# A change to a kernel

A Trainium2 kernel in raw Bass. Each change is traced through the code before it is run; then its result is given, and at the end why.

## The inputs

From the reference program:

~~~python
kernel_name = 'mk_seq_postln_d1_jaxref_r8_8a362b'
~~~

The reference program's inputs, by name, type and shape:

~~~text
L0_attn_x: float32 [16, 512, 128]
L0_attn_Wq: float32 [128, 128]
L0_attn_bq: float32 [128]
L0_attn_Wk: float32 [128, 128]
L0_attn_bk: float32 [128]
L0_attn_Wv: float32 [128, 128]
L0_attn_bv: float32 [128]
L0_attn_Wo: float32 [128, 128]
L0_attn_bo: float32 [128]
L0_attn_Wks: float32 [128]
L0_attn_bks: float32 []
L0_ffn_gate_w: float32 [8, 128]
L0_ffn_w1: float32 [8, 128, 128]
L0_ffn_w2: float32 [8, 128, 128]
L0_ffn_w3: float32 [8, 128, 128]
L0_ffn_w1s: float32 [1, 128, 128]
L0_ffn_w2s: float32 [1, 128, 128]
L0_ffn_w3s: float32 [1, 128, 128]
~~~

## The kernel

This version passes the check below. Parts that the changes do not touch are left out, as marked.

~~~python
from contextlib import ExitStack
import numpy as np
import concourse.bass as bass
from concourse import mybir
ALU = mybir.AluOpType
ACT = mybir.ActivationFunctionType
F32 = mybir.dt.float32
BF16 = mybir.dt.bfloat16
F32R = mybir.dt.float32r
AX_X = mybir.AxisListType.X
P = 128
B, T, C = 16, 512, 128
HEADS = 16
HS = C // HEADS
KEEP = 64
QB = 64
NBLK = T // QB
NCAND = NBLK - 1
EXPERTS = 8
NE = EXPERTS + 1
HIDDEN = 128
TILES = T // P
SCALE = 1.0 / HS ** 0.5
EPS = 1e-5
MASKED = -1e30
KVS = 2 * C + 1
PAIRS = HEADS // 2
GRP = 4
SHARED = EXPERTS
ORDER = [SHARED] + list(range(EXPERTS))
CONST_PARTS = [("ident", P), ("seen", P), ("future", P), ("future0", P), ("before", P),
# ... lines 32 to 48 left out
def post_ln_layer(nc, x, x_t, wq_t, bq, w_kvs, b_kvs, wo_t, bo, gate_t, w1, w3, w2, consts, out):
    gate_dram = nc.dram_tensor("gate_dram", (2, EXPERTS, T), F32, kind="Internal").ap()
    with ExitStack() as ctx:
        def sb(name, shape, dt=F32):
            return ctx.enter_context(nc.sbuf_tensor(name, shape, dt))
        def bank(name):
            return ctx.enter_context(nc.psum_tensor(name, [P, 512], F32))
        def sem(name):
            return ctx.enter_context(nc.semaphore(name))
        n_const = sum(w for _, w in CONST_PARTS)
        table = sb("table", [P, n_const])
        at, tables = 0, {}
# ... lines 61 to 100 left out
        z1 = sb("z1", [P, TILES, C])
        stats = sb("stats", [P, TILES, 6])
        mv = sb("mv", [P, TILES, 2])
# ... lines 104 to 109 left out
        x1t = sb("x1t", [P, 2, T])
        lmax = sb("lmax", [P, TILES])
        lsub = sb("lsub", [P, TILES, EXPERTS])
        lexp = sb("lexp", [P, TILES, EXPERTS])
        lsum = sb("lsum", [P, TILES])
        linv = sb("linv", [P, TILES])
        score = sb("score", [P, TILES, EXPERTS])
        better = sb("better", [P, TILES, EXPERTS, EXPERTS])
        equal = sb("equal", [P, TILES, EXPERTS, EXPERTS])
        rank8 = sb("rank8", [P, TILES, EXPERTS])
# ... lines 120 to 128 left out
        z2 = sb("z2", [P, TILES, C])
        w_in = gate_b[:].rearrange("p e t -> p (e t)")[:, 0:2 * NE * HIDDEN].rearrange(
            "p (w e h) -> p w e h", w=2, e=NE)
        stats2 = sb("stats2", [P, TILES, 6])
        mv2 = sb("mv2", [P, TILES, 2])
        rstd2 = sb("rstd2", [P, TILES])
        y_sb = sb("y_sb", [P, 2, TILES, C])
# ... lines 136 to 138 left out
        bank_o = bank("bank_o")
        bank_m = bank("bank_m")
        bank_g = bank("bank_g")
        bank_u = bank("bank_u")
# ... lines 143 to 163 left out
        y_done = sem("y_done")
        x1t_done = sem("x1t_done")
        logit_done = sem("logit_done")
        gatet_done = sem("gatet_done")
# ... lines 168 to 173 left out
        exp_done = sem("exp_done")
        x1t_ready = sem("x1t_ready")
        lexp_ready = sem("lexp_ready")
        gate_rows_ready = sem("gate_rows_ready")
# ... lines 178 to 187 left out
        attn_ready = sem("attn_ready")
        z1_ready = sem("z1_ready")
        stats_done = sem("stats_done")
        mv_ready = sem("mv_ready")
        x1_ready = sem("x1_ready")
        gate_step = sem("gate_step")
        lsub_ready = sem("lsub_ready")
        gate_ready = sem("gate_ready")
        gated_done = sem("gated_done")
        hid_ready = sem("hid_ready")
        z2_ready = sem("z2_ready")
        stats2_done = sem("stats2_done")
        mv2_ready = sem("mv2_ready")
        waited = sem("waited")
        y_ready = sem("y_ready")
# ... lines 203 to 209 left out
        N_WEIGHTS = 12
        N_MASKED = 2 * NBLK
        PART = NBLK // 2
        QBD_DMAS = 2 * HEADS
        def wait(eng, s, count):
            if not (isinstance(count, int) and count <= 0):
                eng.wait_ge(s, count)
        class Seq:
            def __init__(self, n, half, d=0):
                self.n, self.half = n + (half + d) // 2, (half + d) % 2
                self.b = 2 * self.n + self.half
        LOOP_FROM, LOOP_TO = 2, B - 2
        def steps(eng, step):
            def peeled(b):
                step(b // 2, b % 2, lambda d: 0 <= b + d < B)
            for b in range(LOOP_FROM):
                peeled(b)
            with eng.Fori(0, (LOOP_TO - LOOP_FROM) // 2) as i:
                for half in range(2):
                    step(i + LOOP_FROM // 2, half, lambda d: True)
            for b in range(LOOP_TO, B + 2):
                peeled(b)
        block = ctx.enter_context(nc.Block())
        @block.sync
        def _(sp):
            loads = [(table[:], consts), (wq_sb[:], wq_t), (bq_sb[:], bq), (wkvs_sb[:], w_kvs),
                     (bias_all[:], b_kvs.to_broadcast([P, KVS])),
                     (bias_new[KEEP:P, :], b_kvs.to_broadcast([P - KEEP, KVS])),
                     (wo_sb[:], wo_t), (bo_sb[:], bo.to_broadcast([P, C])), (gate_w[:], gate_t),
                     (w_in[:, 0], w1), (w_in[:, 1], w3), (w2_sb[:], w2)]
            def load_xt(s):
                sp.dma_start(xt_sb[:, s.half, :], x_t[s.b]).then_inc(xt_in[s.half], 16)
            def load_xn(s):
                sp.dma_start(xn_sb[:, s.half, :, :],
                             x[s.b].rearrange("(t p) c -> p t c", p=P)).then_inc(xn_in[s.half], 16)
            def hold(s, count):
                wait(sp, s, count)
                sp.sem_inc(waited, 1)
            def spread_queries(s, part):
                blocks = slice(part * PART, (part + 1) * PART)
                for src, dst in ((q_sb, qbd), (qb_sb, qbd_bf)):
                    for h in range(HEADS):
                        rows = slice(h * HS, (h + 1) * HS)
                        sp.dma_start(dst[rows, blocks, h, :],
                                     src[rows, s.half, :].rearrange("p (k q) -> p k q", q=QB)[:, blocks, :]
                                     ).then_inc(qbd_in[part], 16)
# ... lines 256 to 264 left out
            def step(n, half, has):
                now, nxt, prev, prev2 = Seq(n, half), Seq(n, half, 1), Seq(n, half, -1), Seq(n, half, -2)
                if has(0):
                    hold(b_done, N_MASKED * now.b)
                    spread_queries(now, 1)
                if has(1):
                    hold(kv_done, NCAND * now.b)
                    load_xt(nxt)
                    hold(z1_ready, TILES * now.b)
                    load_xn(nxt)
                    hold(q_ready, nxt.b + 1)
                    hold(b_done, N_MASKED * now.b + NBLK)
                    spread_queries(nxt, 0)
                if has(-2):
                    hold(y_ready, prev2.b + 1)
                    sp.dma_start(out[prev2.b].rearrange("(t p) c -> p t c", p=P),
                                 y_sb[:, prev2.half, :, :]).then_inc(y_out[prev2.half], 16)
            steps(sp, step)
            for half in range(2):
                sp.wait_ge(y_out[half], 16 * (B // 2) + 16)
        @block.gpsimd
        def _(pool):
# ... lines 287 to 293 left out
            def scale_x(s, n):
                if n == 1:
                    pool.wait_ge(gate_in, 16 * s.b + 16)
                    wait(pool, x_lo_ready, NE * s.b)
                else:
                    pool.wait_ge(x_lo_ready, NE * s.b + n)
                pool.tensor_tensor(xe[:], x1t[:, s.half, :], gate_b[:, ORDER[n], :], ALU.mult).then_inc(xe_ready, 1)
            def split_x(s, n):
                src = x1t[:, s.half, :] if n == 0 else xe[:]
                half_ = (s.half + n) % 2
                pool.wait_ge(x_hi_ready, NE * s.b + n + 1)
                pool.tensor_tensor(x_lo[:, half_, :], src, x_hi[:, half_, :], ALU.subtract).then_inc(x_lo_ready, 1)
            def gates_to_dram(s):
                pool.wait_ge(gate_rows_ready, s.b + 1)
                pool.sem_inc(waited, 1)
                pool.dma_start(gate_dram[s.half], gate_rows[:]).then_inc(gate_out, 16)
            def gates_to_all(s):
                pool.wait_ge(gate_out, 16 * s.b + 16)
                wait(pool, xe_ready, EXPERTS * s.b)
                pool.sem_inc(waited, 1)
                pool.dma_start(gate_b[:].rearrange("p e t -> p (e t)"),
                               gate_dram[s.half].rearrange("e t -> (e t)").partition_broadcast(P)
                               ).then_inc(gate_in, 16)
            def step(n, half, has):
                now, prev, prev2 = Seq(n, half), Seq(n, half, -1), Seq(n, half, -2)
                for k in range(NBLK):
                    if k < 5 and has(-2):
                        scale_x(prev2, k + 3)
                        split_x(prev2, k + 3)
                    if k == 0 and has(0):
                        pool.wait_ge(xn_in[now.half], 16 * now.n + 16)
                        pool.tensor_tensor(xn_sb[:, now.half], xn_sb[:, now.half],
                                           bo_sb[:].unsqueeze(1).to_broadcast([P, TILES, C]),
                                           ALU.add).then_inc(res_ready, 1)
                    if k == 2 and has(-1):
                        pool.wait_ge(mv_ready, prev.b + 1)
                        pool.tensor_tensor(var[:], mv[:, :, 1], eps[:], ALU.add).then_inc(var_done, 1)
                        pool.wait_ge(var_done, prev.b + 1)
                        pool.tensor_tensor(rstd[:], var[:], minus_half[:], ALU.pow).then_inc(rstd_ready, 1)
                    if k == 4 and has(-2):
                        scale_x(prev2, 8)
                        split_x(prev2, 8)
                    if k == 5 and has(-1):
                        gates_to_dram(prev)
                        split_x(prev, 0)
                        gates_to_all(prev)
                    if k == 6 and has(-1):
                        scale_x(prev, 1)
                        split_x(prev, 1)
                    if k == 6 and has(-2):
                        pool.wait_ge(mv2_ready, prev2.b + 1)
                        pool.tensor_tensor(var2[:], mv2[:, :, 1], eps[:], ALU.add).then_inc(var2_done, 1)
                        pool.wait_ge(var2_done, prev2.b + 1)
                        pool.tensor_tensor(rstd2[:], var2[:], minus_half[:], ALU.pow).then_inc(rstd2_ready, 1)
                    if k == 7 and has(-1):
                        scale_x(prev, 2)
                        split_x(prev, 2)
            steps(pool, step)
        @block.tensor
        def _(pe):
            def mm(out_, lhs, rhs, start=True, stop=True):
                return pe.matmul(out_, lhs, rhs, start=start, stop=stop, skip_group_check=True)
            m_reader = [None]
            def use_bank_m(reader, count_after):
                if m_reader[0]:
                    pe.wait_ge(*m_reader[0])
                m_reader[0] = (reader, count_after)
            def queries(s):
                pe.wait_ge(xt_in[s.half], 16 * s.n + 16)
                use_bank_m(q_ready, s.b + 1)
                mm(bank_m[:], wq_sb[:], xt_sb[:, s.half, :]).then_inc(q_done, 1)
            def project(s, c):
                wait(pe, mask_ready, NCAND * s.b + c - 1)
                if c == 1:
                    mm(bank_kv[:, 0:KVS], xt_sb[:, s.half, 0:P], wkvs_sb[:]).then_inc(kv_done, 1)
                    return
                mm(bank_kv[KEEP:P, 0:KVS], xt_sb[:, s.half, QB * c:QB * (c + 1)], wkvs_sb[:])
                pe.wait_ge(perm_ready, (NCAND - 1) * s.b + c - 1)
                mm(bank_kv[0:KEEP, 0:KVS], perm[:], kvs[:, c - 2, :]).then_inc(kv_done, 1)
            def turn(s, c):
                pe.wait_ge(kvs_ready, NCAND * s.b + c)
                pe.transpose(bank_kv[:, 3 * P:4 * P], kvs[:, c - 1, 2 * C:KVS].to_broadcast([P, P]), ident)
                use_bank_m(kt_ready, NCAND * s.b + c)
                pe.transpose(bank_m[:, 0:P], kvs[:, c - 1, 0:C], ident).then_inc(tp_done, 1)
            def count(s, c):
                pe.wait_ge(beats_ready, NCAND * s.b + c)
                mm(bank_kv[:, 3 * P:4 * P], seen_bf[:], beats[:], stop=False)
                mm(bank_kv[:, 3 * P:4 * P], ident_bf[:], future_bf[:], start=False).then_inc(count_done, 1)
            def logits_a(s, k, g):
                c = max(k, 1) - 1
                if k % PART == 0 and g == 0:
                    pe.wait_ge(qbd_in[k // PART], QBD_DMAS * 16 * (s.b + 1))
                if k == 0 and g == 0:
                    pe.wait_ge(kt_ready, NCAND * s.b + 1)
                if k > 0 and g == 0:
                    pe.wait_ge(mask_ready, NCAND * s.b + k)
                    pe.wait_ge(kt_ready, NCAND * s.b + k)
                wait(pe, max_ready, N_MASKED * s.b + 2 * k + g)
                mm(bank_a[:], ident_bf[:], mask[:, k, :].unsqueeze(1).to_broadcast([P, 4, P]), stop=False)
                for p in range(4):
                    last = mm(bank_a[:, p * P:(p + 1) * P],
                              qbd_bf[:, k, 8 * g + 2 * p:8 * g + 2 * p + 2, :].rearrange("p h q -> p (h q)"),
                              kt_bf[:, c, :], start=False, stop=p == 3)
                last.then_inc(a_done, 1)
            def logits_b(s, k, g):
                c = max(k, 1) - 1
                wait(pe, exp_done, N_MASKED * s.b + 2 * k + g)
                mm(bank_b[:], kt[:, c, :], qbd[:, k, 8 * g:8 * g + 8, :].rearrange("p h q -> p (h q)"),
                   stop=False)
                mm(bank_b[:], mask[:, k, :], ident_bf[:].unsqueeze(1).to_broadcast([P, 4, P]),
                   start=False, stop=False)
                pe.wait_ge(max_ready, N_MASKED * s.b + 2 * k + g + 1)
                for p in range(4):
                    last = mm(bank_b[:, p * P:(p + 1) * P],
                              rowmax[:, k % 2, 4 * g + p:4 * g + p + 1].to_broadcast([P, P]),
                              negid_bf[:], start=False, stop=p == 3)
                last.then_inc(b_done, 1)
            def values(s, k):
                c = max(k, 1) - 1
                wait(pe, attn_ready, NBLK * s.b + k)
                pe.wait_ge(vals_ready, NCAND * s.b + c + 1)
                pe.wait_ge(exp_done, N_MASKED * s.b + 2 * k + 2)
                if k == 0:
                    pe.wait_ge(weighted, s.b + 1)
                for col in range(2):
                    for pair in range(2):
                        for g in range(GRP):
                            rows = slice(32 * g, 32 * g + 32)
                            lhs = ones_pair[:, pair, :] if col else vals[:, c, pair, rows]
                            h = 4 * g + 2 * pair
                            last = mm(bank_o[rows, P * col:P * (col + 1)], lhs,
                                      probs[:, k % 2, h:h + 2, :].rearrange("p h q -> p (h q)"),
                                      start=col == 0 and pair == 0, stop=pair == 1)
                last.then_inc(o_done, 1)
            def project_out(s, j):
                pe.wait_ge(attn_ready, NBLK * s.b + 2 * j + 2)
                use_bank_m(z1_ready, TILES * s.b + j + 1)
                for h in range(2):
                    last = mm(bank_m[:, 0:C], attn[:, h].rearrange("p k q -> p (k q)"), wo2[:, h, :],
                              start=h == 0, stop=h == 1)
                last.then_inc(y_done, 1)
            def turn_x1(s):
                pe.wait_ge(x1_ready, s.b + 1)
                use_bank_m(x1t_ready, s.b + 1)
                for t in range(TILES):
                    last = pe.transpose(bank_m[:, t * P:(t + 1) * P], x1[:, s.half, t, :], ident)
                last.then_inc(x1t_done, 1)
            def gate_logits(s):
                pe.wait_ge(x1t_ready, s.b + 1)
                use_bank_m(lsub_ready, s.b + 1)
                for t in range(TILES):
                    last = mm(bank_m[:, EXPERTS * t:EXPERTS * (t + 1)], x1t[:, s.half, t * P:(t + 1) * P], gate_w[:])
                last.then_inc(logit_done, 1)
            def turn_gates(s):
                pe.wait_ge(gate_ready, s.b + 1)
                use_bank_m(gate_rows_ready, s.b + 1)
                for t in range(TILES):
                    last = pe.transpose(bank_m[0:EXPERTS, t * P:(t + 1) * P], gate[:, t, :], ident)
                last.then_inc(gatet_done, 1)
            def up(s, n):
                e = ORDER[n]
                wait(pe, hid_ready, NE * s.b + n)
                pe.wait_ge(x_lo_ready, NE * s.b + n + 1)
                if isinstance(s.b, int) and s.b == 0 and n == 0:
                    pe.wait_ge(w_lo_ready, 1)
                hi, lo = x_hi[:, (s.half + n) % 2, :], x_lo[:, (s.half + n) % 2, :]
                for w, (bank_, done) in enumerate(((bank_g, g_done), (bank_u, u_done))):
                    mm(bank_[:], w_hi[:, w, e, :], hi, stop=False)
                    mm(bank_[:], w_hi[:, w, e, :], lo, start=False, stop=False)
                    mm(bank_[:], w_lo[:, w, e, :], hi, start=False).then_inc(done, 1)
            def down(s, n):
                e = ORDER[n]
                pe.wait_ge(hid_ready, NE * s.b + n + 1)
                if n == 0:
                    wait(pe, z2_ready, s.b)
                for t in range(TILES):
                    last = mm(bank_f[:, t * C:(t + 1) * C], hid[:, (s.half + n) % 2, t * P:(t + 1) * P], w2_sb[:, e, :],
                              start=n == 0 and t == 0, stop=n == NE - 1)
                if n == NE - 1:
                    last.then_inc(ffn_done, 1)
            pe.wait_ge(weights_in, 16 * N_WEIGHTS)
            pe.wait_ge(tables_ready, 1)
            queries(Seq(0, 0))
            project(Seq(0, 0), 1)
            turn(Seq(0, 0), 1)
            def step(n, half, has):
                now, nxt, prev, prev2 = Seq(n, half), Seq(n, half, 1), Seq(n, half, -1), Seq(n, half, -2)
                if has(0):
                    m_reader[0] = (kt_ready, NCAND * now.b + 1)
                for k in range(NBLK):
                    if has(0):
                        logits_a(now, k, 0)
                    if k < 6 and has(-2):
                        up(prev2, k + 2)
                    if k >= 6 and has(-1):
                        up(prev, k - 6)
                    if has(0):
                        logits_a(now, k, 1)
                    if k == 4 and has(-1):
                        gate_logits(prev)
                    if k == 5 and has(-1):
                        turn_gates(prev)
                    if has(0) and k > 0:
                        logits_b(now, k - 1, 0)
                    if has(-1) and k == 0:
                        logits_b(prev, NBLK - 1, 0)
                    if has(0) and k < NCAND:
                        count(now, k + 1)
                    if k < 6 and has(-2):
                        down(prev2, k + 1)
                    if k == 6 and has(-2):
                        down(prev2, 8)
                    if k == 7 and has(-1):
                        down(prev, 0)
                    if has(0) and k > 0:
                        logits_b(now, k - 1, 1)
                    if has(-1) and k == 0:
                        logits_b(prev, NBLK - 1, 1)
                    if has(0) and k + 2 <= NCAND:
                        project(now, k + 2)
                    if has(1) and k == NBLK - 1:
                        project(nxt, 1)
                    if k in (4, 6) and has(0):
                        project_out(now, k // 2 - 2)
                    if k in (0, 2) and has(-1):
                        project_out(prev, k // 2 + 2)
                    if k == 5 and has(-2):
                        up(prev2, 8)
                        down(prev2, 7)
                    if k >= 2 and has(0):
                        values(now, k - 2)
                    if k < 2 and has(-1):
                        values(prev, NBLK - 2 + k)
                    if has(0) and k + 2 <= NCAND:
                        turn(now, k + 2)
                    if has(1) and k == NBLK - 1:
                        turn(nxt, 1)
                    if k == 3 and has(-1):
                        turn_x1(prev)
                    if k == 4 and has(1):
                        queries(nxt)
            steps(pe, step)
        @block.scalar
        def _(act):
            act.wait_ge(weights_in, 16 * N_WEIGHTS)
            def queries(s):
                act.wait_ge(q_done, s.b + 1)
                act.activation(q_sb[:, s.half, :], bank_m[:], ACT.Identity, bias=bq_sb[:])
                act.activation(qb_sb[:, s.half, :], bank_m[:], ACT.Identity, bias=bq_sb[:]).then_inc(q_ready, 1)
            def pair_values(s, c):
                act.wait_ge(kvs_ready, NCAND * s.b + c)
                for pair in range(2):
                    last = act.activation(
                        vals[:, c - 1, pair].rearrange("p (g r i) -> p g r i", g=GRP, r=2)[:, :, pair, :],
                        kvs[:, c - 1, C:2 * C].rearrange("p (g r i) -> p g r i", g=GRP, r=2)[:, :, pair, :], ACT.Copy)
                last.then_inc(vals_ready, 1)
            def keys(s, c):
                act.wait_ge(tp_done, NCAND * s.b + c)
                act.activation(kt_bf[:, c - 1, :], bank_m[:, 0:P], ACT.Copy)
                act.activation(kt[:, c - 1, :], bank_m[:, 0:P], ACT.Copy).then_inc(kt_ready, 1)
            def exps(s, k, g):
                act.wait_ge(b_done, N_MASKED * s.b + 2 * k + g + 1)
                act.activation(probs[:, k % 2, 8 * g:8 * g + 8, :].rearrange("p h q -> p (h q)"),
                               bank_b[:], ACT.Exp, scale=SCALE).then_inc(exp_done, 1)
            def tanh(s, n):
                act.wait_ge(g_done, NE * s.b + n + 1)
                act.activation(tanh_g[:], bank_g[:], ACT.Tanh, scale=0.5).then_inc(tanh_done, 1)
            def upper_x(s, n):
                wait(act, u_done, NE * s.b + n - 1)
                if n > 0:
                    act.wait_ge(xe_ready, EXPERTS * s.b + n)
                else:
                    act.wait_ge(x1t_ready, s.b + 1)
                src = x1t[:, s.half, :] if n == 0 else xe[:]
                act.activation(x_hi[:, (s.half + n) % 2, :], src, ACT.Copy).then_inc(x_hi_ready, 1)
            act.activation(w_hi[:], w_in, ACT.Copy).then_inc(w_hi_ready, 1)
            queries(Seq(0, 0))
            pair_values(Seq(0, 0), 1)
            keys(Seq(0, 0), 1)
            def step(n, half, has):
                now, nxt, prev, prev2 = Seq(n, half), Seq(n, half, 1), Seq(n, half, -1), Seq(n, half, -2)
                for k in range(NBLK):
                    if k < 6 and has(-2):
                        tanh(prev2, k + 2)
                    if k >= 6 and has(-1):
                        tanh(prev, k - 6)
                    if k < 5 and has(-2):
                        upper_x(prev2, k + 3)
                    if k == 4 and has(-1):
                        act.wait_ge(lsub_ready, prev.b + 1)
                        act.activation(lexp[:], lsub[:], ACT.Exp).then_inc(lexp_ready, 1)
                    for g in range(2):
                        if has(0) and k > 0:
                            exps(now, k - 1, g)
                        if has(-1) and k == 0:
                            exps(prev, NBLK - 1, g)
                        if k == 5 and g == 0 and has(-1):
                            act.wait_ge(gatet_done, prev.b + 1)
                            act.activation(gate_rows[:], bank_m[0:EXPERTS, :], ACT.Copy).then_inc(gate_rows_ready, 1)
                    if has(0) and k + 2 <= NCAND:
                        pair_values(now, k + 2)
                        keys(now, k + 2)
                    if has(1) and k == NBLK - 1:
                        pair_values(nxt, 1)
                        keys(nxt, 1)
                    if k == 3 and has(-1):
                        act.wait_ge(x1t_done, prev.b + 1)
                        act.activation(x1t[:, prev.half, :], bank_m[:], ACT.Copy).then_inc(x1t_ready, 1)
                    if k == 4 and has(1):
                        queries(nxt)
                    if k == 4 and has(-2):
                        upper_x(prev2, 8)
                    if k == 5 and has(-2):
                        tanh(prev2, 8)
                    if k == 5 and has(-1):
                        upper_x(prev, 0)
                    if k >= 6 and has(-1):
                        upper_x(prev, k - 5)
            steps(act, step)
        @block.vector
        def _(dve):
            dve.memset(qbd_bf[:], 0.0).then_inc(zeroed, 1)
            dve.memset(vals[:], 0.0)
            dve.memset(ones_pair[:], 0.0).then_inc(ones_zeroed, 1)
            dve.memset(bias_new[0:KEEP, :], 0.0)
            dve.wait_ge(ones_zeroed, 1)
            for pair in range(2):
                dve.memset(ones_pair[:, pair, 16 * pair:16 * pair + 16], 1.0)
            dve.wait_ge(weights_in, 16 * N_WEIGHTS)
            dve.tensor_copy(ident_bf[:], ident)
            dve.tensor_scalar(negid_bf[:], ident, -1.0, None, ALU.mult)
            dve.tensor_copy(seen_bf[:], tables["seen"])
            dve.tensor_copy(future_bf[:], tables["future"])
            dve.tensor_scalar(mask[:, 0, :], tables["future0"], MASKED, None, ALU.mult)
            for h in range(2):
                last = dve.tensor_scalar(wo2[:, h, :], wo_sb[:], tables["odd"][:, h:h + 1], None, ALU.mult)
            last.then_inc(tables_ready, 1)
            def candidates(s, c):
                dve.wait_ge(kv_done, NCAND * s.b + c)
                bias = bias_all if c == 1 else bias_new
                dve.tensor_tensor(kvs[:, c - 1, :], bank_kv[:, 0:KVS], bias[:], ALU.add).then_inc(kvs_ready, 1)
            def ranks(s, c):
                dve.wait_ge(tp_done, NCAND * s.b + c)
                own = kvs[:, c - 1, 2 * C:KVS]
                dve.scalar_tensor_tensor(ties[:], bank_kv[:, 3 * P:4 * P], own, tables["before"],
                                         ALU.is_equal, ALU.mult).then_inc(ties_done, 1)
                dve.wait_ge(ties_done, NCAND * s.b + c)
                dve.scalar_tensor_tensor(beats[:], bank_kv[:, 3 * P:4 * P], own, ties[:],
                                         ALU.is_lt, ALU.add, accum_out=wins[:]).then_inc(beats_ready, 1)
                if c < NCAND:
                    dve.wait_ge(beats_ready, NCAND * s.b + c)
                    dve.tensor_scalar(perm[:], tables["slot"], wins[:], None, ALU.is_equal).then_inc(perm_ready, 1)
            def masks(s, c):
                dve.wait_ge(count_done, NCAND * s.b + c)
                dve.tensor_scalar(mask[:, c, :], bank_kv[:, 3 * P:4 * P], KEEP - 0.5, MASKED,
                                  ALU.is_ge, ALU.mult).then_inc(mask_ready, 1)
            def maxima(s, k, g):
                dve.wait_ge(a_done, N_MASKED * s.b + 2 * k + g + 1)
                dve.tensor_reduce(rowmax[:, k % 2, 4 * g:4 * g + 4],
                                  bank_a[:].rearrange("p (a j) -> p a j", a=4), AX_X, ALU.max).then_inc(max_ready, 1)
            def weigh(s):
                dve.wait_ge(exp_done, N_MASKED * s.b + 2)
                e = probs[0:QB, 0, :, :]
                dve.tensor_tensor(e, e, tables["times"][0:QB, :].unsqueeze(1).to_broadcast([QB, HEADS, QB]),
                                  ALU.mult).then_inc(weighted, 1)
            def normalise(s, k):
                dve.wait_ge(o_done, NBLK * s.b + k + 1)
                dve.reciprocal(rden[:].rearrange("p h q -> p (h q)"), bank_o[:, P:2 * P]).then_inc(rden_done, 1)
                dve.wait_ge(rden_done, NBLK * s.b + k + 1)
                dve.tensor_tensor(attn[:, :, k % 2, :], bank_o[:, 0:P].rearrange("p (h q) -> p h q", h=2),
                                  rden[:], ALU.mult).then_inc(attn_ready, 1)
            def residual(s, j):
                dve.wait_ge(y_done, TILES * s.b + j + 1)
                if j == 0:
                    dve.wait_ge(res_ready, s.b + 1)
                dve.tensor_tensor(z1[:, j, :], bank_m[:, 0:C], xn_sb[:, s.half, j, :], ALU.add).then_inc(z1_ready, 1)
            def layernorm_stats(s, z, z_sem, z_count, st, st_sem, mv_, mv_sem):
                dve.wait_ge(z_sem, z_count)
                for t in range(TILES):
                    dve.bn_stats(st[:, t, :], z[:, t, :]).then_inc(st_sem, 1)
                dve.wait_ge(st_sem, TILES * s.b + TILES)
                dve.sem_inc(waited, 1)
                for t in range(TILES):
                    last = dve.bn_aggr(mv_[:, t, :], st[:, t, :])
                last.then_inc(mv_sem, 1)
            def layernorm_apply(s, z, mv_, rstd_, rstd_sem, dst, dst_sem):
                dve.wait_ge(rstd_sem, s.b + 1)
                for t in range(TILES):
                    last = dve.tensor_scalar(dst[:, s.half, t, :], z[:, t, :], mv_[:, t, 0:1], rstd_[:, t:t + 1],
                                             ALU.subtract, ALU.mult)
                last.then_inc(dst_sem, 1)
            over_e = [P, TILES, EXPERTS]
            over_ee = [P, TILES, EXPERTS, EXPERTS]
            def gates_shift(s):
                logits = bank_m[:, 0:TILES * EXPERTS].rearrange("p (t e) -> p t e", e=EXPERTS)
                dve.wait_ge(logit_done, s.b + 1)
                dve.tensor_reduce(lmax[:], logits, AX_X, ALU.max).then_inc(gate_step, 1)
                dve.wait_ge(gate_step, 9 * s.b + 1)
                dve.tensor_tensor(lsub[:], logits, lmax[:].unsqueeze(2).to_broadcast(over_e),
                                  ALU.subtract).then_inc(lsub_ready, 1)
            def gates(s):
                at = [1]
                def step_of(ins):
                    at[0] += 1
                    ins.then_inc(gate_step, 1)
                    dve.wait_ge(gate_step, 9 * s.b + at[0])
                dve.wait_ge(lexp_ready, s.b + 1)
                step_of(dve.tensor_reduce(lsum[:], lexp[:], AX_X, ALU.add))
                step_of(dve.reciprocal(linv[:], lsum[:]))
                step_of(dve.tensor_tensor(score[:], lexp[:], linv[:].unsqueeze(2).to_broadcast(over_e), ALU.mult))
                other = score[:].unsqueeze(2).to_broadcast(over_ee)
                own = score[:].unsqueeze(3).to_broadcast(over_ee)
                step_of(dve.tensor_tensor(equal[:], other, own, ALU.is_equal))
                step_of(dve.tensor_tensor(equal[:].rearrange("p t e f -> p t (e f)"),
                                          equal[:].rearrange("p t e f -> p t (e f)"),
                                          tables["lower8"].unsqueeze(1).to_broadcast([P, TILES, EXPERTS ** 2]),
                                          ALU.mult))
                step_of(dve.tensor_tensor(better[:], other, own, ALU.is_gt))
                step_of(dve.tensor_tensor(better[:], better[:], equal[:], ALU.add))
                step_of(dve.tensor_reduce(rank8[:], better[:], AX_X, ALU.add))
                dve.scalar_tensor_tensor(gate[:], rank8[:], 1.5, score[:], ALU.is_lt, ALU.mult).then_inc(gate_ready, 1)
            def hidden(s, n):
                dve.wait_ge(tanh_done, NE * s.b + n + 1)
                dve.scalar_tensor_tensor(gated[:], tanh_g[:], 1.0, bank_g[:],
                                         ALU.add, ALU.mult).then_inc(gated_done, 1)
                dve.wait_ge(u_done, NE * s.b + n + 1)
                dve.wait_ge(gated_done, NE * s.b + n + 1)
                dve.scalar_tensor_tensor(hid[:, (s.half + n) % 2, :], gated[:], 0.5, bank_u[:],
                                         ALU.mult, ALU.mult).then_inc(hid_ready, 1)
            candidates(Seq(0, 0), 1)
            ranks(Seq(0, 0), 1)
            def step(n, half, has):
                now, nxt, prev, prev2 = Seq(n, half), Seq(n, half, 1), Seq(n, half, -1), Seq(n, half, -2)
                for k in range(NBLK):
                    if has(0):
                        maxima(now, k, 0)
                    if has(0):
                        maxima(now, k, 1)
                    if k == 4 and has(-1):
                        gates_shift(prev)
                    if k < 6 and has(-2):
                        hidden(prev2, k + 2)
                    if has(0) and k < NCAND:
                        masks(now, k + 1)
                    if k >= 6 and has(-1):
                        hidden(prev, k - 6)
                    if k == 3 and has(-1):
                        layernorm_apply(prev, z1, mv, rstd, rstd_ready, x1, x1_ready)
                    if k == 7 and has(-2):
                        dve.wait_ge(y_out[prev2.half], 16 * prev2.n + 16)
                        dve.sem_inc(waited, 1)
                        layernorm_apply(prev2, z2, mv2, rstd2, rstd2_ready, y_sb, y_ready)
                    if k == 1 and has(0):
                        weigh(now)
                    if has(0) and k + 2 <= NCAND:
                        candidates(now, k + 2)
                    if has(1) and k == NBLK - 1:
                        candidates(nxt, 1)
                    if k in (4, 6) and has(0):
                        residual(now, k // 2 - 2)
                    if k in (0, 2) and has(-1):
                        residual(prev, k // 2 + 2)
                    if k == 5 and has(-2):
                        hidden(prev2, 8)
                    if k >= 2 and has(0):
                        normalise(now, k - 2)
                    if k < 2 and has(-1):
                        normalise(prev, NBLK - 2 + k)
                    if has(0) and k + 2 <= NCAND:
                        ranks(now, k + 2)
                    if has(1) and k == NBLK - 1:
                        ranks(nxt, 1)
                    if k == 4 and has(-1):
                        gates(prev)
                    if k == 2 and has(-1):
                        layernorm_stats(prev, z1, z1_ready, TILES * prev.b + TILES, stats, stats_done, mv, mv_ready)
                    if k == 6 and has(-2):
                        dve.wait_ge(ffn_done, prev2.b + 1)
                        dve.tensor_tensor(z2[:], bank_f[:].rearrange("p (t c) -> p t c", c=C), x1[:, prev2.half],
                                          ALU.add).then_inc(z2_ready, 1)
                        layernorm_stats(prev2, z2, z2_ready, prev2.b + 1, stats2, stats2_done, mv2, mv2_ready)
            steps(dve, step)
def kernel(**inputs):
    import concourse.bacc as bacc
    from concourse.bass_utils import run_bass_kernel_spmd
    a = {k.replace("L0_", ""): np.asarray(v) for k, v in inputs.items()}
    experts = {n: np.concatenate([a[f"ffn_{n}"], a[f"ffn_{n}s"]]) for n in ("w1", "w3", "w2")}
    arrays = {
        "x": a["attn_x"],
        "x_t": a["attn_x"].transpose(0, 2, 1),
        "wq_t": a["attn_Wq"].T,
        "bq": a["attn_bq"][:, None],
        "w_kvs": np.concatenate([a["attn_Wk"].T, a["attn_Wv"].T, a["attn_Wks"][:, None]], axis=1),
        "b_kvs": np.concatenate([a["attn_bk"], a["attn_bv"], a["attn_bks"].reshape(1)])[None, :],
        "wo_t": a["attn_Wo"].T,
        "bo": a["attn_bo"][None, :],
        "gate_t": a["ffn_gate_w"].T,
        "w1": experts["w1"].transpose(1, 0, 2),
        "w3": experts["w3"].transpose(1, 0, 2),
        "w2": experts["w2"].transpose(1, 0, 2),
        "consts": shape_constants(),
    }
    nc = bacc.Bacc("TRN2", target_bir_lowering=False, num_devices=1)
    arrays = {f"in_{n}": np.ascontiguousarray(v) for n, v in arrays.items()}
    args = [nc.dram_tensor(n, v.shape, mybir.dt.from_np(v.dtype), kind="ExternalInput").ap() for n, v in arrays.items()]
    args.append(nc.dram_tensor("out_y", (B, T, C), F32, kind="ExternalOutput").ap())
    post_ln_layer(nc, *args)
    r = run_bass_kernel_spmd(nc, [arrays], core_ids=[0])
    return r.results[0]["out_y"]
~~~

## The check

Each version is built for the chip and then run in the instruction-level simulator with its race detector on. The run must end, and the outputs must be finite and agree with the reference within bounds. A version can fail by a data race, a semaphore race, a deadlock, NaN or inf, wrong values, a read of memory that it has not written, or a refusal by the build. The simulator fills memory that was never written with NaN and refuses most reads of bytes that still belong to an earlier tile.

## Change 1, to the kernel above

~~~diff
--- before.py
+++ after.py
@@ -340,7 +340,7 @@
                     if k == 6 and has(-1):
                         scale_x(prev, 1)
                         split_x(prev, 1)
-                    if k == 6 and has(-2):
+                    if k == 7 and has(-2):
                         pool.wait_ge(mv2_ready, prev2.b + 1)
                         pool.tensor_tensor(var2[:], mv2[:, :, 1], eps[:], ALU.add).then_inc(var2_done, 1)
                         pool.wait_ge(var2_done, prev2.b + 1)
@@ -483,14 +483,18 @@
                 for k in range(NBLK):
                     if has(0):
                         logits_a(now, k, 0)
+                    if k == 4 and has(-1):
+                        gate_logits(prev)
                     if k < 6 and has(-2):
                         up(prev2, k + 2)
                     if k >= 6 and has(-1):
                         up(prev, k - 6)
+                    if k in (4, 6) and has(0):
+                        project_out(now, k // 2 - 2)
+                    if k in (0, 2) and has(-1):
+                        project_out(prev, k // 2 + 2)
                     if has(0):
                         logits_a(now, k, 1)
-                    if k == 4 and has(-1):
-                        gate_logits(prev)
                     if k == 5 and has(-1):
                         turn_gates(prev)
                     if has(0) and k > 0:
@@ -501,35 +505,31 @@
                         count(now, k + 1)
                     if k < 6 and has(-2):
                         down(prev2, k + 1)
+                    if k == 5 and has(-2):
+                        up(prev2, 8)
+                        down(prev2, 7)
                     if k == 6 and has(-2):
                         down(prev2, 8)
                     if k == 7 and has(-1):
                         down(prev, 0)
+                    if k >= 2 and has(0):
+                        values(now, k - 2)
+                    if k < 2 and has(-1):
+                        values(prev, NBLK - 2 + k)
+                    if k == 3 and has(-1):
+                        turn_x1(prev)
+                    if has(0) and k + 2 <= NCAND:
+                        project(now, k + 2)
+                    if has(1) and k == NBLK - 1:
+                        project(nxt, 1)
                     if has(0) and k > 0:
                         logits_b(now, k - 1, 1)
                     if has(-1) and k == 0:
                         logits_b(prev, NBLK - 1, 1)
                     if has(0) and k + 2 <= NCAND:
-                        project(now, k + 2)
-                    if has(1) and k == NBLK - 1:
-                        project(nxt, 1)
-                    if k in (4, 6) and has(0):
-                        project_out(now, k // 2 - 2)
-                    if k in (0, 2) and has(-1):
-                        project_out(prev, k // 2 + 2)
-                    if k == 5 and has(-2):
-                        up(prev2, 8)
-                        down(prev2, 7)
-                    if k >= 2 and has(0):
-                        values(now, k - 2)
-                    if k < 2 and has(-1):
-                        values(prev, NBLK - 2 + k)
-                    if has(0) and k + 2 <= NCAND:
                         turn(now, k + 2)
                     if has(1) and k == NBLK - 1:
                         turn(nxt, 1)
-                    if k == 3 and has(-1):
-                        turn_x1(prev)
                     if k == 4 and has(1):
                         queries(nxt)
             steps(pe, step)
@@ -691,26 +691,27 @@
                 dve.wait_ge(gate_step, 9 * s.b + 1)
                 dve.tensor_tensor(lsub[:], logits, lmax[:].unsqueeze(2).to_broadcast(over_e),
                                   ALU.subtract).then_inc(lsub_ready, 1)
-            def gates(s):
-                at = [1]
-                def step_of(ins):
-                    at[0] += 1
-                    ins.then_inc(gate_step, 1)
-                    dve.wait_ge(gate_step, 9 * s.b + at[0])
+            def gate_chain(s, ins, at):
+                ins.then_inc(gate_step, 1)
+                dve.wait_ge(gate_step, 9 * s.b + at)
+            def pairs_of(s):
+                return (score[:].unsqueeze(2).to_broadcast(over_ee), score[:].unsqueeze(3).to_broadcast(over_ee))
+            def gates_softmax(s):
                 dve.wait_ge(lexp_ready, s.b + 1)
-                step_of(dve.tensor_reduce(lsum[:], lexp[:], AX_X, ALU.add))
-                step_of(dve.reciprocal(linv[:], lsum[:]))
-                step_of(dve.tensor_tensor(score[:], lexp[:], linv[:].unsqueeze(2).to_broadcast(over_e), ALU.mult))
-                other = score[:].unsqueeze(2).to_broadcast(over_ee)
-                own = score[:].unsqueeze(3).to_broadcast(over_ee)
-                step_of(dve.tensor_tensor(equal[:], other, own, ALU.is_equal))
-                step_of(dve.tensor_tensor(equal[:].rearrange("p t e f -> p t (e f)"),
-                                          equal[:].rearrange("p t e f -> p t (e f)"),
-                                          tables["lower8"].unsqueeze(1).to_broadcast([P, TILES, EXPERTS ** 2]),
-                                          ALU.mult))
-                step_of(dve.tensor_tensor(better[:], other, own, ALU.is_gt))
-                step_of(dve.tensor_tensor(better[:], better[:], equal[:], ALU.add))
-                step_of(dve.tensor_reduce(rank8[:], better[:], AX_X, ALU.add))
+                gate_chain(s, dve.tensor_reduce(lsum[:], lexp[:], AX_X, ALU.add), 2)
+                gate_chain(s, dve.reciprocal(linv[:], lsum[:]), 3)
+                gate_chain(s, dve.tensor_tensor(score[:], lexp[:], linv[:].unsqueeze(2).to_broadcast(over_e),
+                                                ALU.mult), 4)
+                other, own = pairs_of(s)
+                gate_chain(s, dve.tensor_tensor(equal[:], other, own, ALU.is_equal), 5)
+                ee = equal[:].rearrange("p t e f -> p t (e f)")
+                gate_chain(s, dve.tensor_tensor(ee, ee, tables["lower8"].unsqueeze(1).to_broadcast(
+                    [P, TILES, EXPERTS ** 2]), ALU.mult), 6)
+            def gates_choose(s):
+                other, own = pairs_of(s)
+                gate_chain(s, dve.tensor_tensor(better[:], other, own, ALU.is_gt), 7)
+                gate_chain(s, dve.tensor_tensor(better[:], better[:], equal[:], ALU.add), 8)
+                gate_chain(s, dve.tensor_reduce(rank8[:], better[:], AX_X, ALU.add), 9)
                 dve.scalar_tensor_tensor(gate[:], rank8[:], 1.5, score[:], ALU.is_lt, ALU.mult).then_inc(gate_ready, 1)
             def hidden(s, n):
                 dve.wait_ge(tanh_done, NE * s.b + n + 1)
@@ -727,32 +728,34 @@
                 for k in range(NBLK):
                     if has(0):
                         maxima(now, k, 0)
+                    if k == 4 and has(-1):
+                        gates_shift(prev)
+                    if k == 5 and has(-1):
+                        gates_choose(prev)
+                    if k == 7 and has(-2):
+                        layernorm_stats(prev2, z2, z2_ready, prev2.b + 1, stats2, stats2_done, mv2, mv2_ready)
+                    if k in (4, 6) and has(0):
+                        residual(now, k // 2 - 2)
+                    if k in (0, 2) and has(-1):
+                        residual(prev, k // 2 + 2)
                     if has(0):
                         maxima(now, k, 1)
-                    if k == 4 and has(-1):
-                        gates_shift(prev)
                     if k < 6 and has(-2):
                         hidden(prev2, k + 2)
-                    if has(0) and k < NCAND:
-                        masks(now, k + 1)
                     if k >= 6 and has(-1):
                         hidden(prev, k - 6)
+                    if k == 2 and has(-1):
+                        layernorm_stats(prev, z1, z1_ready, TILES * prev.b + TILES, stats, stats_done, mv, mv_ready)
                     if k == 3 and has(-1):
                         layernorm_apply(prev, z1, mv, rstd, rstd_ready, x1, x1_ready)
+                    if k == 4 and has(-1):
+                        gates_softmax(prev)
                     if k == 7 and has(-2):
                         dve.wait_ge(y_out[prev2.half], 16 * prev2.n + 16)
                         dve.sem_inc(waited, 1)
                         layernorm_apply(prev2, z2, mv2, rstd2, rstd2_ready, y_sb, y_ready)
-                    if k == 1 and has(0):
-                        weigh(now)
-                    if has(0) and k + 2 <= NCAND:
-                        candidates(now, k + 2)
-                    if has(1) and k == NBLK - 1:
-                        candidates(nxt, 1)
-                    if k in (4, 6) and has(0):
-                        residual(now, k // 2 - 2)
-                    if k in (0, 2) and has(-1):
-                        residual(prev, k // 2 + 2)
+                    if has(0) and k < NCAND:
+                        masks(now, k + 1)
                     if k == 5 and has(-2):
                         hidden(prev2, 8)
                     if k >= 2 and has(0):
@@ -760,18 +763,19 @@
                     if k < 2 and has(-1):
                         normalise(prev, NBLK - 2 + k)
                     if has(0) and k + 2 <= NCAND:
+                        candidates(now, k + 2)
+                    if has(1) and k == NBLK - 1:
+                        candidates(nxt, 1)
+                    if k == 1 and has(0):
+                        weigh(now)
+                    if has(0) and k + 2 <= NCAND:
                         ranks(now, k + 2)
                     if has(1) and k == NBLK - 1:
                         ranks(nxt, 1)
-                    if k == 4 and has(-1):
-                        gates(prev)
-                    if k == 2 and has(-1):
-                        layernorm_stats(prev, z1, z1_ready, TILES * prev.b + TILES, stats, stats_done, mv, mv_ready)
                     if k == 6 and has(-2):
                         dve.wait_ge(ffn_done, prev2.b + 1)
                         dve.tensor_tensor(z2[:], bank_f[:].rearrange("p (t c) -> p t c", c=C), x1[:, prev2.half],
                                           ALU.add).then_inc(z2_ready, 1)
-                        layernorm_stats(prev2, z2, z2_ready, prev2.b + 1, stats2, stats2_done, mv2, mv2_ready)
             steps(dve, step)
 def kernel(**inputs):
     import concourse.bacc as bacc
~~~

### Trace

1. Hunks in order.
 - Pool: the `var2`/`rstd2` pair moves from `k == 6` to `k == 7` (`mv2_ready`, `var2_done`, `rstd2_ready`).
 - PE, first: `gate_logits(prev)` goes ahead of `up`; `project_out` goes ahead of `logits_a(now, k, 1)` (`bank_m`, `attn_ready`, `z1_ready`, `lsub_ready`).
 - PE, second: `up(prev2, 8)`/`down(prev2, 7)`, `values`, `turn_x1` and `project` all go ahead of `logits_b(.., 1)`; `turn` stays after it. So `turn_x1(prev)` now precedes `turn(now, 5)` at k = 3 (`bank_m`, `x1t_ready`, `kt_ready`, `tp_done`).
 - Vector, first: `gates` is split into `gates_softmax` and `gates_choose`, with fixed `gate_step` counts 2 to 9.
 - Vector, second: `residual`, `masks`, `candidates`, `weigh`, both `layernorm_stats` and the gate parts are reordered. No new buffer appears.
 - The scalar and sync blocks have no hunk.

2. Pool and the second layer norm. Vector writes `z2` at k = 6 and takes its stats at k = 7, after `maxima(now, 7, 0)`. Pool waits for `mv2_ready` at k = 7, then raises `rstd2_ready`; Vector reads it later in its own k = 7, in `layernorm_apply(prev2, ...)`. Pool's preceding work in that step is `scale_x(prev, 1)` and `split_x(prev, 1)`, which need `gate_in` and ACT's `upper_x` but nothing from Vector after k = 7's stats. This move closes on `pool.wait_ge(mv2_ready, prev2.b + 1)`.

3. The gate split. `gates_shift` raises `gate_step` to 9b+1. `gates_softmax` brings it to 9b+6, with 2, 3, 4, 5, 6 awaited in turn; `gates_choose` brings it to 9b+9. That is nine increments per sequence, which matches the factor 9. `better` reads `score` and `equal` after the waits at 4 and 6. `gates_softmax` sits at k = 4 and needs `lexp_ready`; ACT issues that exponential at k = 4 before its `exps`, on `lsub_ready` from `gates_shift` earlier in Vector's k = 4. The counts hold.

4. First trip, b = 0 (`has(0)` and `has(1)` only). At k = 4 PE runs `logits_a(4,0)`, `project_out(0,0)`, `logits_a(4,1)`. `project_out` waits `attn_ready >= 2`, which `normalise(now, 1)` gave at Vector's k = 3. Vector runs `maxima(4,0)`, `residual(0)`, `maxima(4,1)`, the same order. `normalise(now, 2)` overwrites `attn` half 0, but it waits for `o_done`, from `values(2)`, issued after `project_out`; matmuls complete in program order by the Trainium skill's TensorE page. So `attn` is safe.

5. Does `project` ahead of `logits_b(.., 1)` stall in b = 0? `project(now, k+2)` waits `mask_ready` for k+1, which `masks(now, k+1)` gives on `count_done`, and `count(now, k+1)` precedes it on PE. `perm_ready` needs `ranks(now, k+1)`, from the previous k. `candidates(now, k+2)` follows `normalise(now, k-2)` on Vector, just as `project` follows `values(now, k-2)` on PE. `weigh` at k = 1 waits `exp_done >= 2`; ACT's `exps(0,1)` needs `logits_b(0,1)`, which PE reaches before `turn(now, 3)`. Nothing in this trip waits on itself.

6. `bank_m` chain in b = 0, k = 4: `project_out(0,0)`, then `turn(now, 6)` waits `z1_ready >= 1`, then `queries(nxt)` waits `kt_ready >= 6`. ACT runs `keys(now, 6)` and only then `queries(nxt)`. Writers and readers agree in order there.

7. Second trip, b = 1 (prev.b = 0), k = 0 to 2. `project_out(prev, 2)` waits `attn_ready >= 6`, and `kt_ready >= 8` from the reset `m_reader[0] = (kt_ready, NCAND * now.b + 1)`; both were given in b = 0's k = 7. At k = 2 `project_out(prev, 3)` waits `attn_ready >= 8`, from `normalise(prev, 7)` at k = 1. `residual(prev, 3)` lifts `z1_ready` to 4, the stats follow, Pool produces `rstd_ready = 1` at its k = 2, and Vector's k = 3 apply raises `x1_ready = 1`. `turn(now, 4)` runs at k = 2 and ACT's `keys(now, 4)` brings `kt_ready` to 11.

8. b = 1, k = 3 on PE. After `values(now, 1)` comes `turn_x1(prev)`: it waits `x1_ready >= 1` (met) and then, through `use_bank_m(x1t_ready, s.b + 1)`, the former reader `kt_ready >= 11` (met). It transposes into all of `bank_m`, raises `x1t_done` to 1, and leaves `m_reader[0] = (x1t_ready, 1)`. `project(now, 5)` and `logits_b(now, 2, 1)` follow. Then `turn(now, 5)` writes `bank_kv` and calls `use_bank_m(kt_ready, NCAND * s.b + c)`. That emits `pe.wait_ge(x1t_ready, 1)`, ahead of `pe.transpose(bank_m[:, 0:P], ...)` whose increment would make `tp_done` 7 + 5 = 12.

9. Who raises `x1t_ready`? Only ACT, in its own k = 3. The unaltered order there is: `exps(now, 2, 0)`, `exps(now, 2, 1)`, `pair_values(now, 5)`, `keys(now, 5)`, and after those `if k == 3 and has(-1):` with `act.activation(x1t[:, prev.half, :], bank_m[:], ACT.Copy).then_inc(x1t_ready, 1)`.
 `keys(now, 5)` begins with `act.wait_ge(tp_done, NCAND * s.b + c)`, that is `tp_done >= 12`. Before PE's `turn(now, 5)` that count is 11.

10. Can anything break the circle? PE holds at `x1t_ready >= 1` with the value 0. ACT holds at `tp_done >= 12` with the value 11. `tp_done` is raised only in `turn`, on PE; `x1t_ready` only by that one ACT instruction. The architecture page of the Trainium skill gives each engine its own instruction stream, and PE's only reordering pulls a weight load ahead of matmuls, while ACT is strict FIFO by the TensorE page. Neither can step past its wait. The order before the change was `turn(now, 5)`, then `turn_x1(prev)`, which matches ACT; the hunk inverts it on PE alone.

11. Does ACT get that far, so that this is the stall met? `exps(now, 2, 1)` needs `logits_b(now, 2, 1)`, issued before `turn`. `pair_values(now, 5)` needs `kvs_ready >= 12`, from `candidates(now, 5)`, which follows `project(now, 5)` on Vector. Vector then stops in `ranks(now, 5)` at `tp_done >= 12`, a third engine behind the same cycle.

12. Could a race precede it? `probs[(k-1) % 2]` is rewritten by `exps(now, k-1)` only after `logits_b(now, k-1, 0)`, which PE issues after `values(now, k-3)`. `weigh` is awaited by `values(now, 0)` through `weighted`. `bank_kv` columns 0 to 256 are rewritten by `project` after `mask_ready`. Each of these is ordered in the trips reached.

13. Weighing: the gate split, the Pool move and the `project_out`/`residual` pair all hold together. The one fault is the cycle between PE's `turn(now, 5)` and ACT's `keys(now, 5)` at b = 1, k = 3. It depends on no timing, since both orders are fixed, and b = 1 is among the peeled steps, before the loop. The forecast is a deadlock there, with no output for sequence 0 written.

Verdict before the run: it deadlocks (chance of passing: 2 in 100).

### Result

The version deadlocked.

~~~text
DeadlockException: Deadlock detected!
simulate(): machine quiescent with 25 timeline(s) still parked — deadlock:
  core 0 I-1678: parked on SemWait { wait: SyncWait { sync_type: semaphore, id: 135, ant_name: Some("x1t_ready"), wait_mode: sem_ge_imm, wait_value: Some(1), wait_reg: None }, receive_overhead_ns: 29 }
  core 0 I-216: parked on SemWait { wait: SyncWait { sync_type: semaphore, id: 131, ant_name: Some("q_ready"), wait_mode: sem_ge_imm, wait_value: Some(3), wait_reg: None }, receive_overhead_ns: 0 }
  core 0 I-5143: parked on SemWait { wait: SyncWait { sync_type: semaphore, id: 119, ant_name: Some("tp_done"), wait_mode: sem_ge_imm, wait_value: Some(12), wait_reg: None }, receive_overhead_ns: 8 }
[cut]
~~~

## Trying a fix

Steps 9 and 10 found this: I-1678 is PE at `x1t_ready` 1, I-5143 waits for `tp_done` 12, and I-216 fits SP's `q_ready` 3. The same slip at k = 5: `hidden(prev2, 8)` now precedes `candidates(now, 7)`, while ACT keeps `pair_values(now, 7)` before `tanh(prev2, 8)`. ACT must follow both orders.

~~~diff
--- before.py
+++ after.py
@@ -591,4 +591,9 @@
                             act.wait_ge(gatet_done, prev.b + 1)
                             act.activation(gate_rows[:], bank_m[0:EXPERTS, :], ACT.Copy).then_inc(gate_rows_ready, 1)
+                    if k == 3 and has(-1):
+                        act.wait_ge(x1t_done, prev.b + 1)
+                        act.activation(x1t[:, prev.half, :], bank_m[:], ACT.Copy).then_inc(x1t_ready, 1)
+                    if k == 5 and has(-2):
+                        tanh(prev2, 8)
                     if has(0) and k + 2 <= NCAND:
                         pair_values(now, k + 2)
@@ -597,13 +602,8 @@
                         pair_values(nxt, 1)
                         keys(nxt, 1)
-                    if k == 3 and has(-1):
-                        act.wait_ge(x1t_done, prev.b + 1)
-                        act.activation(x1t[:, prev.half, :], bank_m[:], ACT.Copy).then_inc(x1t_ready, 1)
                     if k == 4 and has(1):
                         queries(nxt)
                     if k == 4 and has(-2):
                         upper_x(prev2, 8)
-                    if k == 5 and has(-2):
-                        tanh(prev2, 8)
                     if k == 5 and has(-1):
                         upper_x(prev, 0)
~~~

ACT now copies `x1t` before `keys(now, 5)`, as PE turns them, and runs `tanh(prev2, 8)` before `pair_values(now, 7)`, so Vector can leave `hidden(prev2, 8)` and reach `candidates(now, 7)`. Nothing that PE issues before `logits_b(now, 4, 1)` waits for `tanh(prev2, 8)` or for Vector's work from `hidden(prev2, 8)` on, so ACT's preceding `exps` do not block. No count changes. `tanh_g` stays guarded by `hid_ready` in `up`. What remains is the risk of another order slip or a race in the long reordering. Chance of passing: 88 in 100.

The patched version passed the check.

The pass confirms that the patched orders run to the end with outputs within bounds; the patched version was not run on a chip. It cures the first cycle. The `tanh` hunk was not tested alone. "ACT must follow both orders" is too strong: `turn_x1` after `turn` on PE and `candidates` before `hidden(prev2, 8)` on Vector would also serve. Given up: `pair_values(now, 5)` with `keys(now, 5)` running ahead of the `x1t` copy, and `pair_values(now, 7)` with `keys(now, 7)` running ahead of `tanh(prev2, 8)`.

## Why change 1 failed

In-order streams deadlock when their program orders and their waits together form a cycle. Two streams may meet shared work in different orders as long as no such cycle closes; here the matching orders had kept one from closing. For `bank_m`, PE's `turn` before `turn_x1` matched ACT's `keys` before the `x1t` copy. For the later pair, Vector's `candidates` before `hidden(prev2, 8)` matched ACT's `pair_values` before `tanh`.

A chip would hang as well: by the TensorE page of the Trainium skill, matmuls stay in program order and ScalarE is strict FIFO.

The trace in hindsight. Steps 8 to 10 decided it, and their counts hold.

Step 13 is false in "The one fault is the cycle". At b = 2, k = 5 there is another: Vector's `hidden(prev2, 8)` waits for `tanh_done >= 9`. ACT issues that tanh after `pair_values(now, 7)`, which waits for `kvs_ready >= 21`, and `candidates(now, 7)`, which raises it, now follows `hidden(prev2, 8)`. The first cycle hides it, so no run showed it; the patched version does not have it.

The first result settles only the cycle at b = 1. The patched version's pass covers the later trips and the Pool move, with both ACT moves in place. The word "only" in steps 9 and 10, on who raises the two semaphores, also takes in left-out lines of the sync and Pool blocks; the deadlock that was met bears it out.

To carry over. When work is reordered on some engines of a kernel with hand-placed semaphores, compare each moved pair with the order of its partners on every other engine, changed or not, and look for a cycle of waits, including waits carried by a shared-bank helper such as `use_bank_m`. After finding one cycle, check the remaining moved pairs in later trips too.
